# A change to a kernel

A Trainium2 kernel in Tile. Each change is traced through the code before it is run; then its result is given, and at the end why.

## The reference

~~~python
import numpy as np
import jax
import jax.numpy as jnp
def _softmax(x, axis=-1):
    return jax.nn.softmax(x, axis=axis)
def _gelu(x):
    return jax.nn.gelu(x, approximate=True)
def _silu(x):
    return jax.nn.silu(x)
def _sigmoid(x):
    return jax.nn.sigmoid(x)
def _layernorm(x, axis=-1, eps=1e-05):
    m = jnp.mean(x, axis=axis, keepdims=True)
    v = jnp.var(x, axis=axis, keepdims=True)
    return (x - m) / jnp.sqrt(v + eps)
def _scatter_add(tgt, idx, src, axis=0):
    return tgt.at[idx].add(src)
def _segment_sum(src, seg, n):
    return jax.ops.segment_sum(src, seg, n)
kernel_name = 'mk_seq_preln_d1_jaxref_r4_43890f'
def setup_inputs(seed: int=0):
    np.random.seed(seed)
    _w = jnp.asarray
    def _L0_attn_setup():
        import jax, jax.numpy as jnp
        import numpy as np
        HEADS = 32
        key = jax.random.key(seed)
        ks = jax.random.split(key, 5)
        H = 1024
        B, S = (2, 512)
        w_scale = 1.0 / np.sqrt(H)
        return {'x': jax.random.normal(ks[0], (B, S, H), dtype=jnp.float32), 'attn_qkvw': jax.random.normal(ks[1], (H, 3 * H), dtype=jnp.float32) * w_scale, 'attn_qkvb': jax.random.normal(ks[2], (3 * H,), dtype=jnp.float32) * 0.02, 'attn_ow': jax.random.normal(ks[3], (H, H), dtype=jnp.float32) * w_scale, 'attn_ob': jax.random.normal(ks[4], (H,), dtype=jnp.float32) * 0.02}
    _L0_attn_in = _L0_attn_setup()
    def _L0_ffn_setup():
        import jax, jax.numpy as jnp
        import numpy as np
        D = 1024
        F = 2752
        B, S = (4, 512)
        key = jax.random.key(seed)
        k_x, k_g, k_u, k_d = jax.random.split(key, 4)
        scale = 0.02
        return {'x': jax.random.normal(k_x, (B, S, D), dtype=jnp.float32), 'W_gate': jax.random.normal(k_g, (F, D), dtype=jnp.float32) * scale, 'W_up': jax.random.normal(k_u, (F, D), dtype=jnp.float32) * scale, 'W_down': jax.random.normal(k_d, (D, F), dtype=jnp.float32) * scale}
    _L0_ffn_in = _L0_ffn_setup()
    _d = {'L0_attn_x': _L0_attn_in['x'], 'L0_attn_attn_qkvw': _L0_attn_in['attn_qkvw'], 'L0_attn_attn_qkvb': _L0_attn_in['attn_qkvb'], 'L0_attn_attn_ow': _L0_attn_in['attn_ow'], 'L0_attn_attn_ob': _L0_attn_in['attn_ob'], 'L0_ffn_W_gate': _L0_ffn_in['W_gate'], 'L0_ffn_W_up': _L0_ffn_in['W_up'], 'L0_ffn_W_down': _L0_ffn_in['W_down']}
    _x0 = _d['L0_attn_x']
    _d['L0_attn_x'] = jax.random.normal(jax.random.fold_in(jax.random.key(seed), 1), (2, 1024, 1024), dtype=_x0.dtype)
    del _x0
    return _d
def reference(L0_attn_x, L0_attn_attn_qkvw, L0_attn_attn_qkvb, L0_attn_attn_ow, L0_attn_attn_ob, L0_ffn_W_gate, L0_ffn_W_up, L0_ffn_W_down):
    def _L0_attn_ref(x, attn_qkvw, attn_qkvb, attn_ow, attn_ob):
        import jax, jax.numpy as jnp
        import numpy as np
        HEADS = 32
        B, S, H = x.shape
        hd = H // HEADS
        scale = 1.0 / np.sqrt(hd)
        qkv = x @ attn_qkvw + attn_qkvb
        qkv = qkv.reshape(B, S, 3, HEADS, hd)
        q = jnp.transpose(qkv[:, :, 0], (0, 2, 1, 3))
        k = jnp.transpose(qkv[:, :, 1], (0, 2, 1, 3))
        v = jnp.transpose(qkv[:, :, 2], (0, 2, 1, 3))
        scores = jnp.einsum('bhqd,bhkd->bhqk', q, k) * scale
        probs = jax.nn.softmax(scores, axis=-1)
        ctx = jnp.einsum('bhqk,bhkd->bhqd', probs, v)
        ctx = jnp.transpose(ctx, (0, 2, 1, 3)).reshape(B, S, H)
        return ctx @ attn_ow + attn_ob
    def _L0_ffn_ref(x, W_gate, W_up, W_down):
        import jax, jax.numpy as jnp
        import numpy as np
        D = 1024
        F = 2752
        B, S = (4, 512)
        out_shape = x.shape[:-1] + (W_down.shape[0],)
        xt = x.reshape(-1, x.shape[-1])
        up = xt @ W_up.T
        gate = jax.nn.silu(xt @ W_gate.T)
        y = gate * up @ W_down.T
        return y.reshape(out_shape)
    x = L0_attn_x
    x = x + _L0_attn_ref(_layernorm(x, axis=-1), L0_attn_attn_qkvw, L0_attn_attn_qkvb, L0_attn_attn_ow, L0_attn_attn_ob)
    x = x + _L0_ffn_ref(_layernorm(x, axis=-1), L0_ffn_W_gate, L0_ffn_W_up, L0_ffn_W_down)
    return x
_drawn_inputs = setup_inputs
def setup_inputs(seed=0):
    import zlib
    import numpy as np
    out = dict(_drawn_inputs(seed))
    spreads = {}
    factors = {'L0_attn_attn_qkvb': 2.756, 'L0_attn_attn_ob': 2.815}
    for name, (base, spread) in spreads.items():
        noise = np.random.default_rng([zlib.crc32(name.encode()), seed]).standard_normal(out[name].shape)
        drawn = base * np.exp(spread * noise) if base else spread * noise
        out[name] = jnp.asarray(drawn.astype(out[name].dtype))
    for name, factor in factors.items():
        out[name] = (out[name] * factor).astype(out[name].dtype)
    return out
~~~

## The kernel

This version passes the check below.

~~~python
import math
from contextlib import ExitStack
import concourse.bass as bass
import concourse.tile as tile
from concourse import mybir
from concourse._compat import with_exitstack
from concourse.masks import make_identity
F32 = mybir.dt.float32
F32R = mybir.dt.float32r
AF = mybir.ActivationFunctionType
ALU = mybir.AluOpType
AX = mybir.AxisListType
P = 128
HEADS = 32
HD = 32
NH = 512
EPS = 1e-5
PART = 4
DRAM = bass.MemoryType.DRAM
class Steps:
    def __init__(self):
        self.items = []
    def add(self, fn, cost=0.0, needs=None, gives=None, beat=False):
        self.items.append((fn, cost, needs, gives, beat))
    def slack(self, cost):
        self.add(lambda: None, cost)
    @property
    def cost(self):
        return sum(i[1] for i in self.items)
class Emitter:
    def __init__(self):
        self.done = set()
        self.clock = 0.0
        self.put_off = []
    def later(self, delay, fn, gives=None):
        self.put_off.append((self.clock + delay, len(self.put_off), fn, gives))
    def settle(self, everything=False):
        while True:
            due = [p for p in self.put_off if p is not None and (everything or p[0] <= self.clock)]
            if not due:
                return
            first = min(due, key=lambda p: p[:2])
            self.put_off[self.put_off.index(first)] = None
            first[2]()
            if first[3] is not None:
                self.done.add(first[3])
    def run(self, fill, paced=None, side=()):
        paced = Steps() if paced is None else paced
        left = fill.cost + paced.cost
        beats = sum(i[4] for i in paced.items)
        due = self.clock
        def ready(q):
            return q.items and (q.items[0][2] is None or q.items[0][2] in self.done)
        while fill.items or paced.items:
            q = next((q for q in side if ready(q)), None)
            if q is None:
                go = ready(paced)
                if go and paced.items[0][4] and self.clock < due and ready(fill):
                    go = False
                q = paced if go else fill if ready(fill) else None
            if q is None:
                waiting = [p for p in self.put_off if p is not None]
                assert waiting, ("the steps wait for each other", fill.items[:1], paced.items[:1])
                self.clock = min(p[0] for p in waiting)
                self.settle()
                continue
            fn, cost, needs, gives, beat = q.items.pop(0)
            if beat:
                each = left / beats
                due = max(due, self.clock - each) + each
                beats -= 1
            fn()
            self.clock += cost
            if q is fill or q is paced:
                left -= cost
            if gives is not None:
                self.done.add(gives)
            self.settle()
def merged(main, side):
    out, m, n = Steps(), len(main.items), len(side.items)
    for i, step in enumerate(main.items):
        out.items.append(step)
        out.items.extend(side.items[i * n // m : (i + 1) * n // m])
    return out
class Stream:
    def __init__(self, bufs):
        self.bufs, self.loads, self.at = bufs, [], 0
    def next(self):
        if self.at < len(self.loads):
            self.at += 1
            self.loads[self.at - 1]()
    def begin(self):
        for _ in range(self.bufs):
            self.next()
@with_exitstack
def preln_block_kernel(
    ctx: ExitStack,
    tc: tile.TileContext,
    x: bass.AP,
    w_qk: bass.AP,
    w_v: bass.AP,
    b_qk: bass.AP,
    b_v: bass.AP,
    w_o: bass.AP,
    b_o: bass.AP,
    w_gu: bass.AP,
    w_gu_tail: bass.AP,
    w_dn: bass.AP,
    out: bass.AP,
):
    nc = tc.nc
    B, S, H = x.shape
    G = w_qk.shape[0]
    KC = H // P
    NT = S // P
    NS = S // NH
    NHF = H // NH
    TB = NH // P
    NFULL = w_gu.shape[0]
    F = w_dn.shape[0]
    FT = F - NFULL * P
    assert 2 * FT == P
    HPG = P // HD
    SCALE = 1.0 / math.sqrt(HD)
    MM4, MM1 = 855.0, 230.0
    QTR = 4
    LAG = 3
    RUN = 2
    RING = NT + LAG + RUN + 2
    const = ctx.enter_context(tc.tile_pool(name="const", bufs=1))
    lin = ctx.enter_context(tc.tile_pool(name="lin", bufs=1))
    att = ctx.enter_context(tc.tile_pool(name="att", bufs=1))
    dram = ctx.enter_context(tc.tile_pool(name="dram", bufs=1, space=DRAM))
    psum = ctx.enter_context(tc.tile_pool(name="psum", bufs=1, space=bass.MemoryType.PSUM))
    def ltile(shape, tag, bufs, name, dt=F32):
        return lin.tile(shape, dt, tag=tag, bufs=bufs, name=name)
    def T(name):
        return ltile([P, KC, NH], "T", 2, name)
    def D(name):
        return ltile([P, NH], "D", 10, name)
    def Hs(name):
        return ltile([P, 4, NH], "H", 2, name)
    def M(name):
        return ltile([P, KC // 2, P], "M", 9, name)
    def X(name):
        return ltile([P, H], "X", 5, name)
    def Sm(name, dt=F32):
        return ltile([P, NH], *(("S", 5) if dt == F32 else ("Sr", 3)), name, dt)
    def Pt(name):
        return att.tile([P, S], F32, tag="p", bufs=RING, name=name)
    def lps(name, shape=(P, NH)):
        return psum.tile(list(shape), F32, tag="lin", bufs=3, name=name)
    def small(shape, tag, bufs, name):
        return const.tile(shape, F32, tag=tag, bufs=bufs, name=name)
    ident = const.tile([P, P], F32, tag="ident", name="ident")
    make_identity(nc, ident)
    eps_t = const.tile([P, 1], F32, tag="eps", name="eps_t")
    nc.vector.memset(eps_t, EPS)
    bqk_t = const.tile([P, 2 * G], F32, tag="bqk", name="bqk_t")
    def dtile(shape, name):
        return dram.tile(shape, F32, tag=name, name=name)
    dq = {
        (b, g, w): dtile([P, 4, S], f"dq{b}_{g}_{w}")
        for b in range(B)
        for g in range(G)
        for w in range(2)
    }
    dv = {(b, hf): dtile([S, NH], f"dv{b}_{hf}") for b in range(B) for hf in range(NHF)}
    dctx = {(b, i): dtile([H // QTR, S], f"dctx{b}_{i}") for b in range(B) for i in range(QTR)}
    dsum = {(b, i): dtile([HEADS // QTR, S], f"dsum{b}_{i}") for b in range(B) for i in range(QTR)}
    drec = {(b, i): dtile([HEADS // QTR, S], f"drec{b}_{i}") for b in range(B) for i in range(QTR)}
    dws = [dtile([P, 4, NH], f"dws{c}") for c in range(NFULL)]
    em = Emitter()
    wst = Stream(9)
    dst = Stream(10)
    def layernorm(src, dst_, name, on_act=False):
        st = small([P, NHF, nc.vector.BN_STATS_DIM], "st", 3, f"st_{name}")
        for i in range(NHF):
            nc.vector.bn_stats(st[:, i, :], src[:, i * NH : (i + 1) * NH])
        mv = small([P, nc.vector.BN_AGGR_DIM], "mv", 3, f"mv_{name}")
        nc.vector.bn_aggr(mv, st.rearrange("p a b -> p (a b)"))
        sd = small([P, 1], "sd", 3, f"sd_{name}")
        nc.scalar.activation(sd, mv[:, 1:2], AF.Sqrt, bias=eps_t, scale=1.0)
        rstd = small([P, 1], "rstd", 3, f"rstd_{name}")
        nc.vector.reciprocal(rstd, sd)
        if on_act:
            shift = small([P, 1], "shift", 3, f"shift_{name}")
            nc.vector.tensor_scalar(shift, mv[:, 0:1], rstd, -1.0, ALU.mult, ALU.mult)
            nc.scalar.activation(dst_, src, AF.Identity, bias=shift, scale=rstd)
        else:
            nc.vector.tensor_scalar(dst_, src, mv[:, 0:1], rstd, ALU.subtract, ALU.mult)
    def transpose_steps(q, dstT, src, t, name):
        def go(hf):
            pt = lps(f"pt_{name}_{hf}", (P, 4, P))
            for i in range(4):
                kc = hf * 4 + i
                nc.tensor.transpose(pt[:, i, :], src()[:, kc * P : (kc + 1) * P], ident)
            d = dstT()[:, hf * 4 : hf * 4 + 4, t * P : (t + 1) * P]
            if hf % 2 == 0:
                nc.vector.tensor_copy(d, pt)
            else:
                nc.scalar.copy(d, pt)
        for hf in range(KC // 4):
            q.add(lambda hf=hf: go(hf), 860.0)
    xnT = {}
    def ln1(b):
        tiles = {}
        def load(t):
            tiles[t] = X(f"x_{b}_{t}")
            nc.sync.dma_start(tiles[t], x[b, t * P : (t + 1) * P, :])
        def norm(t):
            layernorm(tiles[t], tiles[t], f"a{b}_{t}", on_act=True)
        def alloc(s):
            xnT[b, s] = T(f"xnT_{b}_{s}")
        def turn(q, u):
            if u % TB == 0:
                q.add(lambda: alloc(u // TB))
            transpose_steps(
                q, lambda: xnT[b, u // TB], lambda: tiles[u], u % TB, f"a{b}_{u}"
            )
        return load, norm, turn
    wqk = {}
    def plan_wqk(b, g):
        def load(w, hk):
            t = M(f"wqk_{b}_{g}_{w}_{hk}")
            nc.sync.dma_start(t, w_qk[g][:, w, hk * KC // 2 : (hk + 1) * KC // 2, :])
            wqk[b, g, w, hk] = t
        for w in range(2):
            for hk in range(2):
                wst.loads.append(lambda w=w, hk=hk: load(w, hk))
    qk_ps = {}
    def qk_steps(q, b, g, halves=None):
        halves = range(NS) if halves is None else halves
        if 0 in halves:
            plan_wqk(b, g)
        def store(w, s, hl, part):
            rows = dq[b, g, w][:, :, s * NH : (s + 1) * NH].rearrange("p (a c) n -> p a c n", a=2)
            rows = rows[:, hl, :, :] if w == 0 else rows[:, :, hl, :]
            src = part.bitcast(F32)
            dup = bass.AP(src.tensor, src.offset, [src.ap[0], [0, 2], src.ap[1]])
            nc.sync.dma_start(rows, dup)
        def project(w, s, kc):
            if kc == 0:
                qk_ps[w, s] = lps(f"pq_{b}_{g}_{w}_{s}")
            ps = qk_ps[w, s]
            hk, k = divmod(kc, KC // 2)
            nc.tensor.matmul(
                ps,
                wqk[b, g, w, hk][:, k, :],
                xnT[b, s][:, kc, :],
                start=(kc == 0),
                stop=(kc == KC - 1),
            )
            if s == NS - 1 and k == KC // 2 - 1:
                wst.next()
            if kc < KC - 1:
                return
            bias = bqk_t[:, w * G + g : w * G + g + 1]
            full = Sm(f"qf_{b}_{g}_{w}_{s}")
            nc.scalar.activation(
                full, ps, AF.Identity, bias=bias, scale=SCALE if w == 0 else 1.0
            )
            hi = Sm(f"hi_{b}_{g}_{w}_{s}", F32R)
            nc.gpsimd.tensor_copy(hi, full)
            lo = Sm(f"lo_{b}_{g}_{w}_{s}", F32R)
            nc.gpsimd.tensor_tensor(lo, full, hi.bitcast(F32), ALU.subtract)
            last = w == 1 and s == NS - 1
            em.later(4000.0, lambda: store(w, s, 0, hi))
            em.later(5500.0, lambda: store(w, s, 1, lo), ("qk", b, g) if last else None)
        for s in halves:
            for w in range(2):
                for kc in range(KC):
                    last = w == 1 and s == NS - 1 and kc == KC - 1
                    q.add(
                        lambda w=w, s=s, kc=kc: project(w, s, kc),
                        MM4,
                        gives=("proj", b, g) if last else None,
                    )
    vst = {}
    def v_steps(q, b, hf, tiles=None):
        tiles = range(NT) if tiles is None else tiles
        st = vst.setdefault((b, hf), {"w": {}})
        cols = slice(hf * NH, (hf + 1) * NH)
        def load_w(kc):
            st["w"][kc] = D(f"wv_{b}_{hf}_{kc}")
            nc.sync.dma_start(st["w"][kc], w_v[:, kc, cols])
        if 0 in tiles:
            for kc in range(KC):
                dst.loads.append(lambda kc=kc: load_w(kc))
        def load_b():
            st["b"] = Sm(f"bv_{b}_{hf}")
            nc.sync.dma_start(st["b"], b_v[cols].partition_broadcast(P))
        def store(t, vv):
            nc.sync.dma_start(dv[b, hf][t * P : (t + 1) * P, :], vv)
        def project(t, kc):
            if kc == 0:
                st["ps"] = lps(f"pvv_{b}_{hf}_{t}")
            nc.tensor.matmul(
                st["ps"],
                xnT[b, t // TB][:, kc, (t % TB) * P : (t % TB + 1) * P],
                st["w"][kc],
                start=(kc == 0),
                stop=(kc == KC - 1),
            )
            if t == NT - 1:
                dst.next()
            if kc < KC - 1:
                return
            vv = Sm(f"vv_{b}_{hf}_{t}")
            nc.vector.tensor_tensor(vv, st["ps"], st["b"], ALU.add)
            last = t == NT - 1
            em.later(3000.0, lambda: store(t, vv), ("v", b, hf) if last else None)
        if 0 in tiles:
            q.add(load_b)
        for t in tiles:
            for kc in range(KC):
                q.add(lambda t=t, kc=kc: project(t, kc), MM4)
    vones = [const.tile([P, NT, 2, HD], F32, tag=f"vones{i}", name=f"vones{i}") for i in range(3)]
    for t in vones:
        nc.gpsimd.memset(t[:, :, 1, :], 1.0)
    class Head:
        def __init__(self, b, h):
            self.b, self.h, self.g = b, h, h // HPG
            self.hf = self.g // (G // NHF)
            self.name = f"{b}_{h}"
            self.v = vones[(b * HEADS + h) % 3]
            self.p = {}
        def load(self):
            r = (self.h % HPG) * HD
            self.qk = []
            for w, tag in ((0, "qs"), (1, "ks")):
                t = att.tile([P, S], F32R, tag=tag, bufs=2, name=f"{tag}_{self.name}")
                src = dq[self.b, self.g, w][r : r + HD, :, :].rearrange("d c n -> (d c) n")
                nc.sync.dma_start(t.bitcast(F32), src)
                self.qk.append(t)
        def load_v(self):
            c = (self.h * HD) % NH
            nc.sync.dma_start(
                self.v[:, :, 0, :],
                dv[self.b, self.hf][:, c : c + HD].rearrange("(c p) n -> p c n", p=P),
            )
        def scores(self, kt):
            q, k = self.qk
            ps = psum.tile([P, S], F32, tag="s", bufs=2, name=f"s_{self.name}_{kt}")
            for s in range(NS):
                nc.tensor.matmul(
                    ps[:, s * NH : (s + 1) * NH],
                    k[:, kt * P : (kt + 1) * P],
                    q[:, s * NH : (s + 1) * NH],
                    start=True,
                    stop=True,
                )
            p = self.p[kt] = Pt(f"p_{self.name}_{kt}")
            nc.scalar.copy(p, ps)
            if kt == 1:
                self.top = att.tile([P, S], F32, tag="top", bufs=1, name=f"top_{self.name}")
                nc.vector.tensor_tensor(self.top, ps, self.p[0], ALU.max)
            elif kt > 1:
                nc.vector.tensor_tensor(self.top, ps, self.top, ALU.max)
            if kt == NT - 1:
                self.maximum()
        def maximum(self):
            part = small([P, HD], "part", 2, f"part_{self.name}")
            n = HD // NS
            for s in range(NS):
                turned = att.tile([P, NH], F32, tag="turned", bufs=1, name=f"turned_{self.name}_{s}")
                nc.vector.transpose(turned, self.top[:, s * NH : (s + 1) * NH])
                nc.vector.tensor_reduce(
                    part[:, s * n : (s + 1) * n],
                    turned.rearrange("p (b j) -> p b j", j=HD),
                    AX.X,
                    ALU.max,
                )
            partT = small([P, HD], "partT", 2, f"partT_{self.name}")
            nc.vector.transpose(partT, part)
            d1 = dram.tile([P, HD], F32, tag="d1", bufs=3, name=f"d1_{self.name}")
            d2 = dram.tile([S], F32, tag="d2", bufs=3, name=f"d2_{self.name}")
            groups = small([HD, P // HD, HD], "groups", 2, f"groups_{self.name}")
            neg = small([HD, HD], "neg", 2, f"neg_{self.name}")
            def gather():
                nc.sync.dma_start(groups, d1.rearrange("(a b) i -> b a i", b=HD))
            def reduce():
                nc.vector.tensor_reduce(
                    neg, groups.rearrange("b a i -> b i a"), AX.X, ALU.max, negate=True
                )
            def spread():
                self.m = att.tile([P, S], F32, tag="m", bufs=2, name=f"m_{self.name}")
                nc.sync.dma_start(self.m, d2.partition_broadcast(P))
            em.later(4500.0, lambda: nc.sync.dma_start(d1, partT))
            em.later(7000.0, gather)
            em.later(10000.0, reduce)
            em.later(10500.0, lambda: nc.sync.dma_start(d2.rearrange("(b i) -> b i", i=HD), neg))
            em.later(13000.0, spread, ("max", self.b, self.h))
        def less_maximum(self, kt):
            p = self.p[kt]
            eng = nc.vector if kt % 4 == 3 else nc.gpsimd
            eng.tensor_tensor(p, p, self.m, ALU.add)
        def exponential(self, kt):
            nc.scalar.activation(self.p[kt], self.p[kt], AF.Exp)
        def values(self, kt):
            if kt == 0:
                self.acc = psum.tile([P, NH], F32, tag="acc", bufs=1, name=f"acc_{self.name}")
            for s in range(NS):
                nc.tensor.matmul(
                    self.acc[s * 2 * HD : (s + 1) * 2 * HD, :],
                    self.v[:, kt, :, :].rearrange("p a n -> p (a n)"),
                    self.p[kt][:, s * NH : (s + 1) * NH],
                    start=(kt == 0),
                    stop=(kt == NT - 1),
                )
            if kt == NT - 1:
                self.finish()
        def finish(self):
            part, n = divmod(self.h, HEADS // QTR)
            cs = Sm(f"cs_{self.name}")
            nc.scalar.copy(cs, self.acc)
            def store(s):
                r = 2 * s * HD
                cols = slice(s * NH, (s + 1) * NH)
                nc.sync.dma_start(
                    dctx[self.b, part][n * HD : (n + 1) * HD, cols], cs[r : r + HD, :]
                )
                nc.sync.dma_start(dsum[self.b, part][n : n + 1, cols], cs[r + HD : r + HD + 1, :])
            em.later(2500.0, lambda: store(0))
            em.later(2600.0, lambda: store(1), ("ctx", self.b, self.h))
    def attention_steps(cut):
        heads = [Head(b, h) for b in range(B) for h in range(HEADS)]
        lists = [Steps(), Steps()]
        total = len(heads) * NT
        q = lists[0]
        def load_step(k):
            if k < len(heads):
                q.add(heads[k].load, needs=("qk", heads[k].b, heads[k].g))
        load_step(0)
        for n in range(total + NT + LAG + 2):
            if n == cut:
                q = lists[1]
            k, kt = divmod(n, NT)
            if n < total:
                if kt == 0:
                    load_step(k + 1)
                if n == 0:
                    q.add(lambda: em.later(9000.0, lambda: None, ("first",)))
                    q.add(lambda: None, needs=("first",))
                if kt == 2:
                    q.add(heads[k].load_v, needs=("v", heads[k].b, heads[k].hf))
                q.add(lambda k=k, kt=kt: heads[k].scores(kt), 2 * MM1, beat=True)
            else:
                q.add(lambda: None, beat=True)
            k, kt = divmod(n - NT - LAG, NT)
            if 0 <= k < len(heads):
                needs = ("max", heads[k].b, heads[k].h)
                q.add(lambda k=k, kt=kt: heads[k].less_maximum(kt), needs=needs)
            k, kt = divmod(n - NT - LAG - 1, NT)
            if 0 <= k < len(heads):
                q.add(lambda k=k, kt=kt: heads[k].exponential(kt))
            k, kt = divmod(n - NT - LAG - 2, NT)
            if 0 <= k < len(heads) and kt % RUN == RUN - 1:
                for v in range(kt - RUN + 1, kt + 1):
                    q.add(lambda k=k, v=v: heads[k].values(v), MM4)
        return lists
    ctxT = {}
    def prep_ctx(b):
        def recip(i):
            cols = HEADS // QTR * S // P
            sm = small([P, cols], "sums", 2, f"sums_{b}_{i}")
            flat = lambda d: d.rearrange("h s -> (h s)").rearrange("(p c) -> p c", p=P)
            nc.sync.dma_start(sm, flat(dsum[b, i]))
            rc = small([P, cols], "recs", 2, f"recs_{b}_{i}")
            def go():
                nc.vector.reciprocal(rc, sm)
                nc.sync.dma_start(flat(drec[b, i]), rc)
            em.later(4000.0, go, ("rec", b, i))
        def alloc(blk):
            ctxT[b, blk] = T(f"ctx_{b}_{blk}")
        def load(blk, i):
            cols = slice(blk * NH, (blk + 1) * NH)
            n = KC // QTR
            part = ctxT[b, blk][:, i * n : (i + 1) * n, :]
            nc.sync.dma_start(part, dctx[b, i][:, cols].rearrange("(g p) n -> p g n", p=P))
            for g in range(n):
                rec = Sm(f"rec_{b}_{blk}_{i}_{g}")
                for j in range(HPG):
                    nc.sync.dma_start(
                        rec[j * HD : (j + 1) * HD, :],
                        drec[b, i][g * HPG + j, cols].partition_broadcast(HD),
                    )
                nc.gpsimd.tensor_tensor(part[:, g, :], part[:, g, :], rec, ALU.mult)
            em.later(8000.0, lambda: None, ("prep", b, blk, i))
        per = HEADS // QTR
        recips, loads = Steps(), Steps()
        for i in range(QTR):
            recips.add(lambda i=i: recip(i), needs=("ctx", b, (i + 1) * per - 1))
        for blk in range(NS):
            if blk > 0:
                free = ("gu", b, blk - 1)
            else:
                free = ("half", B - 1) if b == 0 else ("gu", b - 1, NS - 1)
            loads.add(lambda blk=blk: alloc(blk), needs=free)
            for i in range(QTR):
                loads.add(lambda blk=blk, i=i: load(blk, i), needs=("rec", b, i))
        return recips, loads
    def oproj_steps(q, b, blk, st):
        st["w"] = {}
        def load_w(hf, g):
            st["w"][hf, g] = D(f"wo_{b}_{blk}_{hf}_{g}")
            nc.sync.dma_start(st["w"][hf, g], w_o[:, g, hf * NH : (hf + 1) * NH])
        for hf in range(NHF):
            for g in range(G):
                dst.loads.append(lambda hf=hf, g=g: load_w(hf, g))
        def load_b(hf):
            st["bo", hf] = Sm(f"bo_{b}_{blk}_{hf}")
            nc.sync.dma_start(st["bo", hf], b_o[hf * NH : (hf + 1) * NH].partition_broadcast(P))
        def load_x(t):
            u = blk * TB + t
            st["x", t] = X(f"x1_{b}_{u}")
            nc.sync.dma_start(st["x", t], x[b, u * P : (u + 1) * P, :])
            for hf in range(NHF):
                xs = st["x", t][:, hf * NH : (hf + 1) * NH]
                nc.gpsimd.tensor_tensor(xs, xs, st["bo", hf], ALU.add)
        def project(hf, t, g):
            if g == 0:
                st["ps"] = lps(f"po_{b}_{blk}_{hf}_{t}")
            nc.tensor.matmul(
                st["ps"],
                ctxT[b, blk][:, g, t * P : (t + 1) * P],
                st["w"][hf, g],
                start=(g == 0),
                stop=(g == G - 1),
            )
            if t == TB - 1:
                dst.next()
            if g == G - 1:
                xs = st["x", t][:, hf * NH : (hf + 1) * NH]
                nc.vector.tensor_tensor(xs, st["ps"], xs, ALU.add)
        def alloc():
            st["xT"] = T(f"xn2T_{b}_{blk}")
        def turn(t):
            transpose_steps(q, lambda: st["xT"], lambda: st["n", t], t, f"f{b}_{blk}_{t}")
        for hf in range(NHF):
            q.add(lambda hf=hf: load_b(hf))
        for t in range(TB):
            q.add(lambda t=t: load_x(t))
        q.slack(6000.0)
        n = KC // QTR
        for hf in range(NHF):
            for t in range(TB):
                for g in range(G):
                    needs = ("prep", b, blk, g // n) if hf == 0 and t == 0 and g % n == 0 else None
                    q.add(lambda hf=hf, t=t, g=g: project(hf, t, g), MM4, needs=needs)
                if hf == NHF - 1:
                    q.add(lambda t=t: norm2(b, blk, t, st))
                    if t == 2:
                        q.add(alloc)
                    if t > 1:
                        turn(t - 2)
        q.add(lambda: None, gives=("oproj", b, blk))
        return turn
    def norm2(b, blk, t, st):
        if t % 2 == 0:
            st["nn", t // 2] = Hs(f"xn2_{b}_{blk}_{t // 2}").rearrange("p (a c) n -> p a (c n)", a=2)
        st["n", t] = st["nn", t // 2][:, t % 2, :]
        layernorm(st["x", t], st["n", t], f"f{b}_{blk}_{t}")
    chunks = list(range(NFULL + 1))
    parts = [chunks[i : i + PART] for i in range(0, len(chunks), PART)]
    def ffn_steps(q, b, blk, st, turn):
        mats = {}
        def load_m(key, src):
            mats[key] = M("m_" + "_".join(str(k) for k in (b, blk) + key))
            nc.sync.dma_start(mats[key], src)
        hk = KC // 2
        quarter = {
            1: lambda c: w_gu[c][:, 0, :hk, :],
            2: lambda c: w_gu[c][:, 0, hk:, :],
            4: lambda c: w_gu[c][:, 1, hk:, :],
        }
        summed = {5: 0, 6: 1, 7: 2, 3: 3}
        def plan_m(c, n):
            if n in quarter:
                src = quarter[n](c)
            else:
                src = dws[c][:, summed[n], :].rearrange("p (k m) -> p k m", k=hk)
            wst.loads.append(lambda: load_m((c, n), src))
        def load_d(c, hf):
            w = st["wd", c, hf] = D(f"wd_{b}_{blk}_{c}_{hf}")
            r0 = min(c * P, F - P)
            nc.sync.dma_start(w, w_dn[r0 : r0 + P, hf * NH : (hf + 1) * NH])
        for pi in range(len(parts)):
            for hf in range(NHF):
                for c in parts[pi]:
                    dst.loads.append(lambda c=c, hf=hf: load_d(c, hf))
        N2 = NH // 2
        sums = {5: 0, 6: 1, 7: 2, 4: 3}
        def combine(i):
            xT = st["xT"]
            if i == 0:
                flat = T(f"sum_{b}_{blk}").rearrange("p a n -> p (a n)")
                st["B"] = flat.rearrange("p (i k n) -> p i k n", i=4, k=hk)
            b11, b12 = xT[:, :hk, :N2], xT[:, :hk, N2:]
            b21, b22 = xT[:, hk:, :N2], xT[:, hk:, N2:]
            t1, t2, t3, t4 = (st["B"][:, j, :, :] for j in range(4))
            in0, in1, out_, eng = (
                (b12, b11, t1, nc.vector),
                (b22, t1, t2, nc.vector),
                (b22, b12, t3, nc.gpsimd),
                (t2, b21, t4, nc.vector),
            )[i]
            eng.tensor_tensor(out_, in0, in1, ALU.subtract)
        def product(c, n, kc):
            if kc == 0:
                st["ps", n] = lps(f"p{n}_{b}_{blk}_{c}", (P, N2))
                if n == 1:
                    st["g", c] = Sm(f"gate_{b}_{blk}_{c}")
                if n == 7:
                    st["u", c] = Sm(f"up_{b}_{blk}_{c}")
            ps = st["ps", n]
            if n in sums:
                rhs = st["B"][:, sums[n], kc, :]
            else:
                half = 0 if n == 1 else hk
                toks = slice(N2, NH) if n == 3 else slice(0, N2)
                rhs = st["xT"][:, half + kc, toks]
            nc.tensor.matmul(
                ps,
                mats[c, n][:, kc, :],
                rhs,
                start=(kc == 0),
                stop=(kc == hk - 1),
            )
            if kc < hk - 1:
                return
            wst.next()
            g0, g1 = st["g", c][:, :N2], st["g", c][:, N2:]
            if n == 1:
                nc.scalar.copy(g1, ps)
            elif n == 2:
                nc.vector.tensor_tensor(g0, ps, g1, ALU.add)
            elif n == 6:
                nc.vector.tensor_tensor(g1, ps, g1, ALU.add)
            else:
                u0, u1 = st["u", c][:, :N2], st["u", c][:, N2:]
                if n == 7:
                    nc.vector.tensor_tensor(u0, ps, g1, ALU.add)
                elif n == 5:
                    nc.vector.tensor_tensor(u1, ps, u0, ALU.add)
                    nc.vector.tensor_tensor(g1, ps, g1, ALU.add)
                elif n == 4:
                    nc.vector.tensor_tensor(u0, u0, ps, ALU.subtract)
                else:
                    nc.vector.tensor_tensor(g1, ps, g1, ALU.add)
                    nc.scalar.activation(st["g", c], st["g", c], AF.Silu)
                    h = st["h", c // PART][:, c % PART, :]
                    nc.vector.tensor_tensor(h, st["g", c], st["u", c], ALU.mult)
        def product_steps(c, order):
            for n in order:
                plan_m(c, n)
                for kc in range(hk):
                    q.add(lambda n=n, kc=kc: product(c, n, kc), MM4 / 2)
        def half_chunk(kc):
            c = NFULL
            if kc == 0:
                st["pt"] = lps(f"pg_{b}_{blk}_{c}")
            ps = st["pt"]
            nc.tensor.matmul(
                ps,
                mats[c, kc // hk][:, kc % hk, :],
                st["xT"][:, kc, :],
                start=(kc == 0),
                stop=(kc == KC - 1),
            )
            if kc % hk == hk - 1:
                wst.next()
            if kc < KC - 1:
                return
            sg = Sm(f"sg_{b}_{blk}_{c}")
            nc.scalar.activation(sg[FT:], ps[:FT], AF.Silu)
            h = st["h", c // PART]
            nc.vector.tensor_tensor(h[FT:, c % PART, :], ps[FT:], sg[FT:], ALU.mult)
        def alloc_h(pi):
            st["h", pi] = Hs(f"h_{b}_{blk}_{pi}")
            if pi == len(parts) - 1:
                nc.gpsimd.memset(st["h", pi][:FT, len(parts[pi]) - 1, :], 0.0)
        def store(t):
            u = blk * TB + t
            nc.sync.dma_start(out[b, u * P : (u + 1) * P, :], st["x", t])
        def down(pi, hf, t, ci):
            part = parts[pi]
            if ci == 0:
                st["pd"] = lps(f"pd_{b}_{blk}_{pi}_{hf}_{t}")
            nc.tensor.matmul(
                st["pd"],
                st["h", pi][:, ci, t * P : (t + 1) * P],
                st["wd", part[ci], hf],
                start=(ci == 0),
                stop=(ci == len(part) - 1),
            )
            if t == TB - 1:
                dst.next()
            if ci == len(part) - 1:
                xs = st["x", t][:, hf * NH : (hf + 1) * NH]
                nc.vector.tensor_tensor(xs, st["pd"], xs, ALU.add)
                if pi == len(parts) - 1 and hf == NHF - 1:
                    em.later(1500.0, lambda: store(t))
        def down_steps(pi):
            for hf in range(NHF):
                for t in range(TB):
                    for ci in range(len(parts[pi])):
                        q.add(lambda hf=hf, t=t, ci=ci: down(pi, hf, t, ci), MM4)
        rest = (6, 7, 5, 4, 3)
        for c in chunks:
            if c % PART == 0:
                q.add(lambda pi=c // PART: alloc_h(pi))
            if c == 0:
                product_steps(0, (1,))
                turn(2)
                product_steps(0, (2,))
                turn(3)
                for i in range(4):
                    q.add(lambda i=i: combine(i))
                product_steps(1, (1, 2))
                product_steps(0, rest)
            elif c == 1:
                product_steps(1, rest)
            elif c < NFULL:
                product_steps(c, (1, 2, 6, 7, 5, 4, 3))
            else:
                for i in range(2):
                    wst.loads.append(
                        lambda i=i: load_m((NFULL, i), w_gu_tail[:, i * hk : (i + 1) * hk, :])
                    )
                for kc in range(KC):
                    q.add(lambda kc=kc: half_chunk(kc), MM4)
                q.add(lambda: None, gives=("gu", b, blk))
            if c % PART == 0 and 0 < c < NFULL - 1:
                down_steps(c // PART - 1)
            if c == NFULL:
                down_steps(len(parts) - 2)
        down_steps(len(parts) - 1)
    def weight_sum_steps():
        q = Steps()
        def start(c):
            hk = KC // 2
            raw = Hs(f"raw{c}").rearrange("p a n -> p (a n)")
            nc.sync.dma_start(raw, w_gu[c].rearrange("p w k m -> p (w k m)"))
            a11, a12, a21, a22 = (raw[:, j * NH : (j + 1) * NH] for j in range(4))
            ws = Hs(f"ws{c}")
            s1, s2, s3, s4 = (ws[:, j, :] for j in range(4))
            def add(out_, in0, in1, op):
                nc.gpsimd.tensor_tensor(out_, in0, in1, op)
            todo = (
                (s1, a21, a22, ALU.add),
                (s2, s1, a11, ALU.subtract),
                (s3, a11, a21, ALU.subtract),
                (s4, a12, s2, ALU.subtract),
            )
            for j, args in enumerate(todo):
                em.later(8000.0 + 3000.0 * j, lambda args=args: add(*args))
            em.later(22000.0, lambda: nc.sync.dma_start(dws[c], ws), ("ws", c))
        for c in range(NFULL):
            q.add(lambda c=c: start(c), needs=("ws", c - 1) if c > 0 else ("v", 0, 0))
        return q
    def joined(qs):
        out_ = Steps()
        for k in qs:
            out_.items.extend(k.items)
        return out_
    with tc.manual_schedule():
        head, fill, keep_qk = Steps(), Steps(), Steps()
        def two(fn, *args, **kw):
            q = Steps()
            fn(q, *args, **kw)
            return q
        def ln_steps(q, b, t0, t1, tools, ahead):
            load, norm, turn = tools
            for t in range(t0, t1):
                if t + ahead < t1:
                    q.add(lambda t=t + ahead: norm(t))
                turn(q, t)
                if t + 5 < NT:
                    q.add(lambda t=t + 5: load(t))
        tools = load, norm, turn = ln1(0)
        for t in range(4):
            head.add(lambda t=t: load(t))
        head.add(lambda: nc.sync.dma_start(bqk_t, b_qk))
        head.add(lambda: nc.gpsimd.tensor_scalar(bqk_t[:, :G], bqk_t[:, :G], SCALE, None, ALU.mult))
        for _ in range(4):
            head.add(wst.next)
        head.add(lambda: load(4))
        for _ in range(8):
            head.add(dst.next)
        for _ in range(5):
            head.add(wst.next)
        head.add(lambda: norm(0))
        ln_steps(head, 0, 0, TB, tools, 1)
        for _ in range(2):
            head.add(dst.next)
        qk_steps(head, 0, 0, [0])
        head.add(lambda: norm(TB))
        side = two(ln_steps, 0, TB, NT, tools, 1)
        head.items += merged(two(v_steps, 0, 0, range(TB)), side).items
        qk_steps(head, 0, 0, [1])
        v_steps(fill, 0, 0, range(TB, NT))
        for g in range(1, G // 2):
            qk_steps(fill, 0, g)
        v_steps(fill, 0, 1)
        for g in range(G // 2, G - 2):
            qk_steps(fill, 0, g)
        tools = load1, norm1, turn1 = ln1(1)
        for t in range(5):
            fill.add(lambda t=t: load1(t))
        qk_steps(fill, 0, G - 2, [0])
        qk_steps(fill, 0, G - 1, [0])
        fill.add(lambda: norm1(0))
        last = two(qk_steps, 0, G - 2, [1])
        qk_steps(last, 0, G - 1, [1])
        fill.items += merged(last, two(ln_steps, 1, 0, TB, tools, 1)).items
        fill.add(lambda: norm1(TB))
        fill.items += merged(
            two(v_steps, 1, 0, range(TB)), two(ln_steps, 1, TB, NT, tools, 1)
        ).items
        v_steps(fill, 1, 0, range(TB, NT))
        for g in range(0, G // 2):
            qk_steps(fill, 1, g)
        v_steps(fill, 1, 1)
        for g in range(G // 2, G - 2):
            qk_steps(fill, 1, g)
        for s in range(NS):
            for g in range(G - 2, G):
                qk_steps(keep_qk, 1, g, [s])
            if s == 0:
                keep_qk.add(lambda: None, gives=("half", 1))
        def tail(q, b):
            for blk in range(NS):
                st = {}
                turn = oproj_steps(q, b, blk, st)
                ffn_steps(q, b, blk, st, turn)
        ffn0, ffn1, keep = Steps(), Steps(), Steps()
        tail(ffn0, 0)
        while keep.cost < 30 * MM4:
            keep.items.insert(0, ffn0.items.pop())
        tail(ffn1, 1)
        first, second = attention_steps(HEADS * NT + 16)
        prep0, prep1 = prep_ctx(0), prep_ctx(1)
        em.run(head)
        em.run(fill, first, side=(*prep0, weight_sum_steps()))
        em.run(joined([keep_qk, ffn0]), second, side=(*prep0, *prep1))
        em.run(keep, side=prep1)
        em.run(ffn1, side=prep1)
        em.settle(True)
def kernel(**inputs):
    import numpy as np
    import concourse.bacc as bacc
    from concourse.bass_utils import run_bass_kernel_spmd
    x = np.ascontiguousarray(inputs["L0_attn_x"])
    qkvw = np.asarray(inputs["L0_attn_attn_qkvw"])
    qkvb = np.asarray(inputs["L0_attn_attn_qkvb"])
    ow = np.asarray(inputs["L0_attn_attn_ow"])
    ob = np.ascontiguousarray(inputs["L0_attn_attn_ob"])
    wg = np.asarray(inputs["L0_ffn_W_gate"])
    wu = np.asarray(inputs["L0_ffn_W_up"])
    wd = np.asarray(inputs["L0_ffn_W_down"])
    H = x.shape[-1]
    F = wg.shape[0]
    G = KC = H // P
    NF = F // P
    gu = np.stack([wg, wu])
    arrays = {
        "in_x": x,
        "in_w_qk": np.ascontiguousarray(
            qkvw[:, : 2 * H].reshape(KC, P, 2, G, P).transpose(3, 1, 2, 0, 4)
        ),
        "in_w_v": np.ascontiguousarray(
            qkvw[:, 2 * H :].reshape(KC, P, H).transpose(1, 0, 2)
        ),
        "in_b_qk": np.ascontiguousarray(qkvb[: 2 * H].reshape(2 * G, P).T),
        "in_b_v": np.ascontiguousarray(qkvb[2 * H :]),
        "in_w_o": np.ascontiguousarray(ow.reshape(KC, P, H).transpose(1, 0, 2)),
        "in_b_o": ob,
        "in_w_gu": np.ascontiguousarray(
            gu[:, : NF * P].reshape(2, NF, P, KC, P).transpose(1, 4, 0, 3, 2)
        ),
        "in_w_gu_tail": np.ascontiguousarray(
            gu[:, NF * P :].reshape(2, F - NF * P, KC, P).transpose(3, 2, 0, 1)
        ).reshape(P, KC, 2 * (F - NF * P)),
        "in_w_dn": np.ascontiguousarray(wd.T),
    }
    nc = bacc.Bacc("TRN2", target_bir_lowering=False, num_devices=1, dynamic_dma_scratch_size=1024)
    args = [
        nc.dram_tensor(name, a.shape, mybir.dt.from_np(a.dtype), kind="ExternalInput").ap()
        for name, a in arrays.items()
    ]
    args.append(nc.dram_tensor("out_0", x.shape, F32, kind="ExternalOutput").ap())
    with tile.TileContext(nc) as tc:
        preln_block_kernel(tc, *args)
    r = run_bass_kernel_spmd(nc, [arrays], core_ids=[0])
    return r.results[0]["out_0"]
~~~

## The check

Each version is built for the chip and then run in the instruction-level simulator with its race detector on. The run must end, and the outputs must be finite and agree with the reference within bounds. A version can fail by a data race, a semaphore race, a deadlock, NaN or inf, wrong values, a read of memory that it has not written, or a refusal by the build. The simulator fills memory that was never written with NaN and refuses most reads of bytes that still belong to an earlier tile. Tile gives a tile its slot at its first write; tiles of one tag take their slots in the order in which the code first writes them, while other ready work may be reordered; a deadlock over slots is found when the kernel is built. The race detector takes semaphore waits and drains, with what follows from them, as order. Queue order serves between TensorE's matmuls and transposes, except in the row-tile case below; on another engine it does not order a compute instruction's write after an earlier compute instruction's read, whatever the distance. It also counts as data races, when nothing orders them, two engines on one PSUM bank and 32-partition quadrant, reads included; two matmuls from different row tiles of one tiling mode into one bank and quadrant; and two Pool instructions in which different Q7 cores both read or both write the same 16 partitions, the cores being counted from each operand's start partition. A wait on an engine's compute instruction covers its earlier compute instructions. Most reads of SBUF or PSUM bytes last written under another tensor's name are refused, padding included.

## Change 1, to the kernel above

~~~diff
--- before.py
+++ after.py
@@ -124,8 +124,8 @@
     SCALE = 1.0 / math.sqrt(HD)
     MM4, MM1 = 855.0, 230.0
     QTR = 4
-    LAG = 3
-    RUN = 2
+    LAG = 2
+    RUN = 4
     RING = NT + LAG + RUN + 2
     const = ctx.enter_context(tc.tile_pool(name="const", bufs=1))
     lin = ctx.enter_context(tc.tile_pool(name="lin", bufs=1))
@@ -160,7 +160,7 @@
     def dtile(shape, name):
         return dram.tile(shape, F32, tag=name, name=name)
     dq = {
-        (b, g, w): dtile([P, 4, S], f"dq{b}_{g}_{w}")
+        (b, g, w): dtile([HPG, 2, HD, S], f"dq{b}_{g}_{w}")
         for b in range(B)
         for g in range(G)
         for w in range(2)
@@ -234,11 +234,8 @@
         if 0 in halves:
             plan_wqk(b, g)
         def store(w, s, hl, part):
-            rows = dq[b, g, w][:, :, s * NH : (s + 1) * NH].rearrange("p (a c) n -> p a c n", a=2)
-            rows = rows[:, hl, :, :] if w == 0 else rows[:, :, hl, :]
-            src = part.bitcast(F32)
-            dup = bass.AP(src.tensor, src.offset, [src.ap[0], [0, 2], src.ap[1]])
-            nc.sync.dma_start(rows, dup)
+            rows = dq[b, g, w][:, hl, :, s * NH : (s + 1) * NH]
+            nc.sync.dma_start(rows, part.bitcast(F32))
         def project(w, s, kc):
             if kc == 0:
                 qk_ps[w, s] = lps(f"pq_{b}_{g}_{w}_{s}")
@@ -318,6 +315,8 @@
     vones = [const.tile([P, NT, 2, HD], F32, tag=f"vones{i}", name=f"vones{i}") for i in range(3)]
     for t in vones:
         nc.gpsimd.memset(t[:, :, 1, :], 1.0)
+    part = const.tile([P, P], F32, tag="part", name="part")
+    nc.vector.memset(part, 0.0)
     class Head:
         def __init__(self, b, h):
             self.b, self.h, self.g = b, h, h // HPG
@@ -326,12 +325,20 @@
             self.v = vones[(b * HEADS + h) % 3]
             self.p = {}
         def load(self):
-            r = (self.h % HPG) * HD
             self.qk = []
             for w, tag in ((0, "qs"), (1, "ks")):
                 t = att.tile([P, S], F32R, tag=tag, bufs=2, name=f"{tag}_{self.name}")
-                src = dq[self.b, self.g, w][r : r + HD, :, :].rearrange("d c n -> (d c) n")
-                nc.sync.dma_start(t.bitcast(F32), src)
+                src = dq[self.b, self.g, w][self.h % HPG]
+                n = 2 * HD
+                if w == 0:
+                    twice = src.rearrange("a d n -> (a d) n")
+                    twice = bass.AP(twice.tensor, twice.offset, [[0, 2], *twice.ap])
+                    nc.sync.dma_start(t.bitcast(F32), twice)
+                else:
+                    for c in range(2):
+                        part = src[c]
+                        twice = bass.AP(part.tensor, part.offset, [[0, 2], *part.ap])
+                        nc.sync.dma_start(t[c * n : (c + 1) * n, :].bitcast(F32), twice)
                 self.qk.append(t)
         def load_v(self):
             c = (self.h * HD) % NH
@@ -360,37 +367,32 @@
             if kt == NT - 1:
                 self.maximum()
         def maximum(self):
-            part = small([P, HD], "part", 2, f"part_{self.name}")
             n = HD // NS
+            self.m = att.tile([P, S], F32, tag="m", bufs=2, name=f"m_{self.name}")
             for s in range(NS):
-                turned = att.tile([P, NH], F32, tag="turned", bufs=1, name=f"turned_{self.name}_{s}")
-                nc.vector.transpose(turned, self.top[:, s * NH : (s + 1) * NH])
+                cols = slice(s * NH, (s + 1) * NH)
+                nc.vector.transpose(self.m[:, cols], self.top[:, cols])
                 nc.vector.tensor_reduce(
                     part[:, s * n : (s + 1) * n],
-                    turned.rearrange("p (b j) -> p b j", j=HD),
+                    self.m[:, cols].rearrange("p (b j) -> p b j", j=HD),
                     AX.X,
                     ALU.max,
                 )
-            partT = small([P, HD], "partT", 2, f"partT_{self.name}")
-            nc.vector.transpose(partT, part)
-            d1 = dram.tile([P, HD], F32, tag="d1", bufs=3, name=f"d1_{self.name}")
             d2 = dram.tile([S], F32, tag="d2", bufs=3, name=f"d2_{self.name}")
-            groups = small([HD, P // HD, HD], "groups", 2, f"groups_{self.name}")
-            neg = small([HD, HD], "neg", 2, f"neg_{self.name}")
-            def gather():
-                nc.sync.dma_start(groups, d1.rearrange("(a b) i -> b a i", b=HD))
-            def reduce():
+            neg = small([HD, HD], "neg", 1, f"neg_{self.name}")
+            def turn():
+                pt = lps(f"top_{self.name}", (P, P))
+                nc.tensor.transpose(pt, part, ident)
                 nc.vector.tensor_reduce(
-                    neg, groups.rearrange("b a i -> b i a"), AX.X, ALU.max, negate=True
+                    neg, pt[:HD, :].rearrange("b (a i) -> b i a", i=HD), AX.X, ALU.max, negate=True
                 )
-            def spread():
-                self.m = att.tile([P, S], F32, tag="m", bufs=2, name=f"m_{self.name}")
-                nc.sync.dma_start(self.m, d2.partition_broadcast(P))
-            em.later(4500.0, lambda: nc.sync.dma_start(d1, partT))
-            em.later(7000.0, gather)
-            em.later(10000.0, reduce)
-            em.later(10500.0, lambda: nc.sync.dma_start(d2.rearrange("(b i) -> b i", i=HD), neg))
-            em.later(13000.0, spread, ("max", self.b, self.h))
+            em.later(5000.0, turn)
+            em.later(7000.0, lambda: nc.sync.dma_start(d2.rearrange("(b i) -> b i", i=HD), neg))
+            em.later(
+                9500.0,
+                lambda: nc.sync.dma_start(self.m, d2.partition_broadcast(P)),
+                ("max", self.b, self.h),
+            )
         def less_maximum(self, kt):
             p = self.p[kt]
             eng = nc.vector if kt % 4 == 3 else nc.gpsimd
@@ -754,8 +756,8 @@
                 (s4, a12, s2, ALU.subtract),
             )
             for j, args in enumerate(todo):
-                em.later(8000.0 + 3000.0 * j, lambda args=args: add(*args))
-            em.later(22000.0, lambda: nc.sync.dma_start(dws[c], ws), ("ws", c))
+                em.later(12000.0 + 7000.0 * j, lambda args=args: add(*args))
+            em.later(44000.0, lambda: nc.sync.dma_start(dws[c], ws), ("ws", c))
         for c in range(NFULL):
             q.add(lambda c=c: start(c), needs=("ws", c - 1) if c > 0 else ("v", 0, 0))
         return q
~~~

### Trace

1. Hunks in order.
 - `LAG` 3→2 and `RUN` 2→4, so `RING` goes from 15 to 16 (tag "p").
 - `dq` becomes [HPG, 2, HD, S] = [4, 2, 32, 1024].
 - `store` writes hi/lo once instead of duplicated.
 - A shared const `part` [128,128] is zeroed once.
 - `load` duplicates q and k on the read side.
 - `maximum` uses `self.m` as scratch, then a PE transpose in a "lin" bank. `turned`, `partT`, `d1` and `groups` go, and `neg` drops to bufs 1.
 - Delays in `maximum` become 5000/7000/9500.
 - Delays in `weight_sum_steps` become 12000 + 7000j, with the `dws` store at 44000 (was 22000).

2. Ring "p". Tile i is written at step n = i. `values` runs at n = idx + 12 when idx % 4 == 3, so tile 0 is read at n = 15 after `scores` has created tile 15. Live: 0..15 = 16 = `RING`. Tile 16 comes at n = 16. The last n is 523, idx 511, 511 % 4 = 3, so the last run is emitted. Fits exactly.

3. `vones`, `acc`, `m`. Head k's last `values` is at 8k+19 and `load_v` of k+3 at 8k+26. `acc` of k+1 opens at 8k+23. `m` of k is last read at 8k+17, and `m` of k+2 is first written at 8k+23. Two `m` buffers suffice.

4. `dq` layout. `part` rows are 128 = 4 heads × 32, and `dq[:, hl, :, cols]` is [4,32,512], the same element order. Head read: q rows are (hi,lo) repeated twice: hi,lo,hi,lo. k: `src[0]` twice, then `src[1]` twice: hi,hi,lo,lo. The old layout ordered rows by (d c) with the same four pairings hh, lh, hl, ll. The sum over 128 rows is the same product in another order. Both halves of both w are stored before `("qk", b, g)`. Correct.

5. Maximum. `nc.vector.transpose` gives m[32a+i, 32b+j] = top[32a+j, 32b+i]. Reduction over j puts it in part[32a+i, b], b = 0..31. The PE transpose gives pt[b, 32a+i], and the reduce over a gives neg[b,i] for query 32b+i. Columns 32..127 of `part` hold the memset zeros, so nothing unwritten is read. The name `part` inside `Head.load` is local; `maximum` has no assignment, so it takes the outer tile.

6. Can `maximum` of head k+1 overwrite `part` before `turn` of k is emitted? `maximum(k+1)` is at n = 8k+15, behind `less_maximum(k,0)` at 8k+10, which needs `("max", b, h)`, given only after `turn`. No. The same order covers single-buffered `neg`.

7. PSUM: lin 3 + s 2×2 + acc 1 = 8 banks. `turn` may come while a projection has a lin bank open. `bv` stays live while more than five "S" tiles pass in the passing code, so slots are not a strict rotation, and a bank freed by an already emitted copy can serve.

8. SBUF in bytes. lin: 32768+20480+16384+18432+20480+10240+6144 = 124928. att: 65536+8192+8192+4096+8192 = 94208. const at 32-byte padding: 512+32+64+6144+512+192+4·96+128+512+512 = 8992. Sum 228128. Limit 229376 − 1024 = 228352. It fits by 224 bytes, provided nothing unseen is reserved.

9. Weight sums: does doubling the delay still leave room? `start(c)` needs `("ws", c-1)`, 44000 after the previous start, for c = 0..20 (NFULL = 21). The queue is handed only to `em.run(fill, first, side=(*prep0, weight_sum_steps()))`. The following run has `side=(*prep0, *prep1)`. The loop ends at `while fill.items or paced.items`, whatever remains in side.

10. Length of that run. Fill in units of 32·855 = 27360:
 - v(0,0) second half 1, qk 1..3 3, v(0,1) 2, qk 4,5 2;
 - qk 6,7 first halves 1, second halves 1;
 - v(1,0) 1+1, qk(1, 0..3) 4, v(1,1) 2, qk(1, 4,5) 2.
 
 That is 20 units = 547200. Transposes: 16·860 = 13760. Fill is 560960.
 Paced: n < 272, so 272·460 = 125120. Values idx 0..259: 260·855 = 222300. Paced is 347420.
 Total 908380, after which the run ends.

11. Could clock jumps lengthen it? A jump needs fill not ready, yet no fill item has `needs`. Beats are about 3300 apart, so group g is projected well before head 4g−1 asks for it: at beat 24 about 80k of fill is done against 54.7k needed, and at beat 248 about 517k against 370k. Near the end, `max` of head 32 is asked three beats after n = 263, about 9.9k later, against a delay of 9500, and fill covers any gap. No lengthening.

12. Start of the chain. `("v", 0, 0)` is given 3000 after the 32nd fill matmul is called: at least 27360 − 855 + 3000 = 29505. Paced work intervenes: `("qk",0,0)` at about 4.6k, `("first",)` 9000 later, then about five beats of 460, so about 31.8k. Start(20) is then at 31.8k + 20·44000 = 911.8k at best. Each link also overshoots to the end of a step of up to 860, about 400 on average, giving roughly 920k.

13. Both exceed 908380. Start(19) falls at about 868–876k and is emitted; its store is a put-off item and settles later. Start(20) stays in the dropped queue, so `nc.sync.dma_start(dws[20], ws)` is never emitted. With 22000 the last start lay near 480k.

14. Reader: `ffn_steps` plans c = 20 < NFULL with `product_steps(c, (1, 2, 6, 7, 5, 4, 3))`. For n in 6, 7, 5, 3, `plan_m` takes `dws[c][:, summed[n], :]`, which `load_m` then reads. The assertion in `run` does not look at side queues, and no `needs` names `("ws", 20)`. So a DRAM tile without any writer is read.

15. Weighing: the layout, maximum and ring changes hold. The SBUF sum is tight but fits. The 44000 delay starves the final weight-sum step on the deterministic emission clock by some 3.5k to 12k. The forecast is a read of never-written DRAM, `dws[20]`. The narrow margin on the count leaves some doubt.

Verdict before the run: it reads memory that it has not written, or goes out of bounds (chance of passing: 14 in 100).

### Result

The version produced NaN or inf.

~~~text
NonfiniteError: dws20_157 has 65536 nan elements, 100%
~~~

## Trying a fix

Step 13, with step 14, found this: `start(20)` stays in the dropped side queue, so `dws[20]` has no writer. `dws20_157` is that tile, and 65536 = 128·512 is one `summed` slice. The `44000.0` link must shorten until all 21 starts fit in the first paced run.

~~~diff
--- before.py
+++ after.py
@@ -758,5 +758,5 @@
             for j, args in enumerate(todo):
                 em.later(12000.0 + 7000.0 * j, lambda args=args: add(*args))
-            em.later(44000.0, lambda: nc.sync.dma_start(dws[c], ws), ("ws", c))
+            em.later(40000.0, lambda: nc.sync.dma_start(dws[c], ws), ("ws", c))
         for c in range(NFULL):
             q.add(lambda c=c: start(c), needs=("ws", c - 1) if c > 0 else ("v", 0, 0))
~~~

With 40000 per link, `start(20)` comes near 832k to 849k, even with 860 of overshoot per link, and its store by about 890k, before 908380. The last addition, at 33000, still precedes each store, and the wider spacing stays. The moved steps change the emission order around the two "H" slots, and wrong values hidden by the NaN remain possible. Both risks look small, since the layout, maximum and space counts hold. Chance of passing: 90 in 100.

The patched version passed the check.

The run confirms that the missing writer was the fault. It ran in the simulator, not on a chip. The patch cures the fault by timing alone and gives up part of the longer store delay. "must shorten" is too strong: the queue could also be passed on to the following `em.run`, which was not tried. The forecast's "832k" should be about 830.4k (30425 + 800000). `em.run` still leaves left-over side items unchecked.

## Why change 1 failed

The deciding rule comes from the code: `em.run` serves a side queue only while `fill.items or paced.items` holds, and what remains is never emitted, without complaint, unless the queue is passed on to a following `em.run`. Before the change `22000.0` protected these lines, with the last start near 480k. On a chip the same program has no writer for `dws[20]`, so it would use whatever DRAM held: harm, by the code.

The trace in hindsight. The forecast of the trace was right. Steps 9 to 14 decided it, by comparing the run's 908380 with the start of the chain plus twenty links of 44000; the links alone make 880000, which would have fitted.

Step 12 is false in "about five beats of 460, so about 31.8k": `heads[k].load_v` at `kt == 2` needs `("v", 0, 0)` and stands before `scores(2)`, so only two beats can come first. The event is due at 26505 + 3000 + 2·460 = 30425. It follows that step 12's "911.8k at best" should be 910425, and the shortfall of "3.5k" in step 15 starts at 2045. The conclusion stands.

The result settles the doubt over this narrow margin. Step 8's limit of 228352 rested on a guess about the reserve. The build finished, so the space fitted. The patched version passed with the other hunks in place, though no run tested each of them alone.

To carry over. When delays in a chained side queue of a hand-clocked emitter grow, multiply the delay by the number of links before the last start, add the time at which the chain begins, compare the sum with the length of the run that serves the queue, and check whether left-over items are dropped silently. Count only the paced steps whose `needs`, and those of every step ahead of them in the queue, are already met.
